# Second DMA-transposed column piece per tile, adjacency loads in halves, and a rebalanced step schedule across the engines

A Trainium2 kernel in raw Bass, reviewed for correctness before it was run.

## The reference

~~~python
import numpy as np
import jax
import jax.numpy as jnp
def _softmax(x, axis=-1):
    return jax.nn.softmax(x, axis=axis)
def _gelu(x):
    return jax.nn.gelu(x, approximate=True)
def _silu(x):
    return jax.nn.silu(x)
def _sigmoid(x):
    return jax.nn.sigmoid(x)
def _layernorm(x, axis=-1, eps=1e-05):
    m = jnp.mean(x, axis=axis, keepdims=True)
    v = jnp.var(x, axis=axis, keepdims=True)
    return (x - m) / jnp.sqrt(v + eps)
def _scatter_add(tgt, idx, src, axis=0):
    return tgt.at[idx].add(src)
def _segment_sum(src, seg, n):
    return jax.ops.segment_sum(src, seg, n)
kernel_name = 'mk_adj_resnorm_d1_adj_r2_4f5836'
def setup_inputs(seed: int=0):
    np.random.seed(seed)
    _w = jnp.asarray
    def _rec_inputs():
        import jax
        import jax.numpy as jnp
        _gk = jax.random.key(seed)
        x = -0.0005207 + 1.001 * jax.random.normal(jax.random.fold_in(_gk, 1), (4096, 128), jnp.float32)
        _a = jax.random.bernoulli(jax.random.fold_in(_gk, 2), 0.000976562, (4096, 4096))
        _a = jnp.logical_or(_a, jnp.swapaxes(_a, -1, -2))
        _a = jnp.logical_or(_a, jnp.eye(4096, dtype=bool))
        adj = _a.astype(jnp.int32)
        return (x, adj)
    x, adj = _rec_inputs()
    def _L0_gnn_setup():
        import math
        import jax, jax.numpy as jnp
        import numpy as np
        N = 4096
        F_IN = 128
        F_OUT = 128
        key = jax.random.key(seed)
        ks = jax.random.split(key, 9)
        s = 1.0 / math.sqrt(F_IN)
        return {'x': jax.random.normal(ks[0], (N, F_IN), dtype=jnp.float32), 'adj': jax.random.randint(ks[1], (N, N), 0, 2, dtype=jnp.int32), 'Wq': jax.random.uniform(ks[2], (F_OUT, F_IN), jnp.float32, -s, s), 'bq': jax.random.uniform(ks[3], (F_OUT,), jnp.float32, -s, s), 'Wk': jax.random.uniform(ks[4], (F_OUT, F_IN), jnp.float32, -s, s), 'bk': jax.random.uniform(ks[5], (F_OUT,), jnp.float32, -s, s), 'Wv': jax.random.uniform(ks[6], (F_OUT, F_IN), jnp.float32, -s, s), 'bv': jax.random.uniform(ks[7], (F_OUT,), jnp.float32, -s, s)}
    _L0_gnn_all = _L0_gnn_setup()
    _L0_gnn_in = {k: v for k, v in _L0_gnn_all.items() if k in ('Wq', 'bq', 'Wk', 'bk', 'Wv', 'bv')}
    del _L0_gnn_all
    return {'x': x, 'adj': adj, 'L0_gnn_Wq': _L0_gnn_in['Wq'], 'L0_gnn_bq': _L0_gnn_in['bq'], 'L0_gnn_Wk': _L0_gnn_in['Wk'], 'L0_gnn_bk': _L0_gnn_in['bk'], 'L0_gnn_Wv': _L0_gnn_in['Wv'], 'L0_gnn_bv': _L0_gnn_in['bv']}
def reference(x, adj, L0_gnn_Wq, L0_gnn_bq, L0_gnn_Wk, L0_gnn_bk, L0_gnn_Wv, L0_gnn_bv):
    import jax
    import jax.numpy as jnp
    def _L0_gnn_ref(x, adj, Wq, bq, Wk, bk, Wv, bv):
        import math
        import jax, jax.numpy as jnp
        import numpy as np
        N = 4096
        F_IN = 128
        F_OUT = 128
        q = x @ Wq.T + bq
        k = x @ Wk.T + bk
        v = x @ Wv.T + bv
        d = q.shape[-1]
        scores = q @ k.T / jnp.sqrt(jnp.asarray(d, q.dtype))
        neg = jnp.asarray(-9000000000000000.0, scores.dtype)
        scores = jnp.where(adj > 0, scores, neg)
        attention = jax.nn.softmax(scores, axis=-1)
        att = attention @ v
        return jax.nn.elu(att)
    x = _layernorm(x + _L0_gnn_ref(x, adj, L0_gnn_Wq, L0_gnn_bq, L0_gnn_Wk, L0_gnn_bk, L0_gnn_Wv, L0_gnn_bv), axis=-1)
    return x
_drawn_inputs = setup_inputs
def setup_inputs(seed=0):
    import zlib
    import numpy as np
    out = dict(_drawn_inputs(seed))
    spreads = {}
    factors = {'L0_gnn_bq': 8.0, 'L0_gnn_bk': 8.0}
    for name, (base, spread) in spreads.items():
        noise = np.random.default_rng([zlib.crc32(name.encode()), seed]).standard_normal(out[name].shape)
        drawn = base * np.exp(spread * noise) if base else spread * noise
        out[name] = jnp.asarray(drawn.astype(out[name].dtype))
    for name, factor in factors.items():
        out[name] = (out[name] * factor).astype(out[name].dtype)
    return out
~~~

## The kernel before

This version passed the check below.

~~~python
import math
from contextlib import ExitStack
import concourse.bass as bass
from concourse import mybir
ALU = mybir.AluOpType
ACT = mybir.ActivationFunctionType
AX_X = mybir.AxisListType.X
F32 = mybir.dt.float32
F16 = mybir.dt.float16
I32 = mybir.dt.int32
P = 128
STEPS = 8
BANK = 512
PIECE = 2 * BANK
MASKED = -9000000000000000.0
EPS = 1e-5
LOG_P_SCALE = 15.0 * math.log(2.0)
DMA_COLS = (PIECE,)
BY_DMA = len(DMA_COLS)
FIRST_PE = sum(DMA_COLS) // BANK
PE_GROUPS = STEPS - FIRST_PE
T_AT = {2: 4, 3: 5, 4: 6, 5: 7, 6: 8, 7: 9}
PV_ORDER = (2, 3, 4, 5, 6, 0, 7, 1)
POOL_OPS = 11
HAS_ATT, HAS_Y, HAS_MEAN = 2, 5, 6
def attention_kernel(nc, x, adj, wq, bq, wk, bk, wv, bv, out):
    N, D = x.shape
    TILES = N // P
    PIECES = N // PIECE
    BLOCKS = BANK // P
    SCALE = float(D) ** -0.5
    VW = 2 * D + 2
    assert D == P and N == STEPS * BANK and TILES % 2 == 0
    with ExitStack() as ctx:
        def sb(name, shape, dt):
            return ctx.enter_context(nc.sbuf_tensor(name, shape, dt))
        def psum(name, shape):
            return ctx.enter_context(nc.psum_tensor(name, shape, F32))
        def sem(name):
            return ctx.enter_context(nc.semaphore(name))
        ps_scores = [psum(f"ps_scores{n}", [P, PIECE]) for n in range(2)]
        ps_t = [psum(f"ps_t{n}", [P, BANK]) for n in range(2)]
        ps_out = [psum(f"ps_out{n}", [P, BANK]) for n in range(2)]
        x_rows = sb("x_rows", [P, TILES, D], F32)
        x_t = sb("x_t", [P, N], F32)
        w_rows = sb("w_rows", [P, 3, D], F32)
        w_t = sb("w_t", [P, 3, D], F32)
        b_cols = sb("b_cols", [P, 2], F32)
        bv_rows = sb("bv_rows", [P, D], F32)
        ident = sb("ident", [P, P], F32)
        q_hi = sb("q_hi", [P, N], F16)
        q_lo = sb("q_lo", [P, N], F16)
        k_hi = sb("k_hi", [P, N], F16)
        k_lo = sb("k_lo", [P, N], F16)
        v_parts = sb("v_parts", [P, TILES, VW], F16)
        v_sb = sb("v_sb", [P, 2, BLOCKS, D], F32)
        adj_sb = [sb(f"adj{n}", [P, N], I32) for n in range(2)]
        mask_sb = [a[:, :].bitcast(F32) for a in adj_sb]
        s_sb = [sb(f"scores{n}", [P, N], F32) for n in range(2)]
        max_parts = sb("max_parts", [P, 2, PIECES], F32)
        neg_max = sb("neg_max", [P, 2], F32)
        p_hi = sb("p_hi", [P, PE_GROUPS, BANK], F16)
        p_lo = sb("p_lo", [P, PE_GROUPS, BANK], F16)
        p_rows = [sb(f"p_rows{c}", [P, 2 * DMA_COLS[c]], F16) for c in range(BY_DMA)]
        p_turned = [[sb(f"p_turned{c}_{n}", [P, 2 * DMA_COLS[c] // P, P], F16) for n in range(2)] for c in range(BY_DMA)]
        max_raw = sb("max_raw", [P, 2], F32)
        recip = sb("recip", [P, 2], F32)
        att2 = sb("att2", [P, 2, 2 * D], F32)
        att_sum = sb("att_sum", [P, 2, D], F32)
        att = sb("att", [P, 2, D], F32)
        neg = sb("neg", [P, 2, D], F32)
        pos = sb("pos", [P, 2, D], F32)
        exp_neg = sb("exp_neg", [P, 2, D], F32)
        res = sb("res", [P, 2, D], F32)
        y = sb("y", [P, 2, D], F32)
        act_junk = sb("act_junk", [P, D], F32)
        y_sum = sb("y_sum", [P, 2], F32)
        neg_mean = sb("neg_mean", [P, 2], F32)
        sq_sum = sb("sq_sum", [P, 2], F32)
        var = sb("var", [P, 2], F32)
        rstd = sb("rstd", [P, 2], F32)
        stat_consts = sb("stat_consts", [P, 5], F32)
        expm1 = sb("expm1", [P, 2, D], F32)
        var_eps = sb("var_eps", [P, 2], F32)
        centred = sb("centred", [P, 2, D], F32)
        y_out = sb("y_out", [P, 2, D], F32)
        w_in = sem("w_in")
        b_in = sem("b_in")
        bv_in = sem("bv_in")
        x_in = [sem(f"x_in{n}") for n in range(4)]
        consts_set = sem("consts_set")
        ident_set = sem("ident_set")
        wt_ready = sem("wt_ready")
        wt_copied = sem("wt_copied")
        xt_ready = sem("xt_ready")
        xt_copied = sem("xt_copied")
        proj_ready = sem("proj_ready")
        proj_hi = sem("proj_hi")
        proj_lo = sem("proj_lo")
        v_ready = sem("v_ready")
        v_copied = sem("v_copied")
        v_lo = sem("v_lo")
        adj_in = [[sem(f"adj_in{n}_{c}") for c in range(PIECES)] for n in range(2)]
        mask_ready = sem("mask_ready")
        scores_ready = sem("scores_ready")
        masked_ready = sem("masked_ready")
        max_found = sem("max_found")
        max_ready = sem("max_ready")
        exp_done = sem("exp_done")
        pt_ready = sem("pt_ready")
        phi_ready = sem("phi_ready")
        plo_ready = sem("plo_ready")
        masking_begun = sem("masking_begun")
        turn_begun = sem("turn_begun")
        rows_hi = sem("rows_hi")
        rows_lo = sem("rows_lo")
        turned = [sem(f"turned{c}") for c in range(BY_DMA)]
        pv_done = sem("pv_done")
        recip_ready = sem("recip_ready")
        att_ready = sem("att_ready")
        relu_ready = sem("relu_ready")
        expneg_ready = sem("expneg_ready")
        ysum_ready = sem("ysum_ready")
        sqsum_ready = sem("sqsum_ready")
        pool_done = sem("pool_done")
        stored = [sem(f"stored{n}") for n in range(2)]
        x_tiled = x.rearrange("(t p) d -> p t d", p=P)
        adj_tiled = adj.rearrange("(t p) m -> t p m", p=P)
        out_tiled = out.rearrange("(t p) d -> t p d", p=P)
        XQ = TILES // 4
        def ps_xt(g):
            return ps_scores[g // 2 % 2][:, g % 2 * BANK:(g % 2 + 1) * BANK]
        ps_proj = ps_t + ps_out
        proj = [("q", 0, 3)] + [("k", g, g % 4) for g in range(STEPS)]
        AHEAD = len(proj)
        proj += [("q", g, g % 2) for g in range(1, STEPS)]
        def q_at(t):
            return [AHEAD + t - 4] if 0 <= t - 4 < STEPS - 1 else []
        def v_at(t):
            return [t - 1] if 0 <= t - 1 < STEPS else []
        def user_before(n):
            return max([m + 1 for m in range(n) if proj[m][2] == proj[n][2]], default=0)
        def last_user(bank):
            return 1 + max(n for n, p in enumerate(proj) if p[2] == bank)
        def ps_v(g):
            return ps_out[g % 2]
        def pv_count(i, g):
            return STEPS * i + PV_ORDER.index(g) + 1
        def exp_count(i, c):
            return PIECES * i + c + 1
        def bank_of(s, g):
            return (PE_GROUPS * s + g - FIRST_PE) % 2
        block = ctx.enter_context(nc.Block())
        @block.sync
        def _(sp):
            for n in range(4):
                if n == 1:
                    sp.dma_start(w_rows[:, 1, :], wk).then_inc(w_in, 16)
                    sp.dma_start(w_rows[:, 0, :], wq).then_inc(w_in, 16)
                    sp.dma_start(w_rows[:, 2, :], wv).then_inc(w_in, 16)
                sp.dma_start(x_rows[:, n * XQ:(n + 1) * XQ, :], x_tiled[:, n * XQ:(n + 1) * XQ, :]).then_inc(x_in[n], 16)
            def load_piece(i, slot, c, first):
                if not first:
                    sp.wait_ge(masked_ready, PIECES * (i - 2) + c + 1)
                cols = slice(c * PIECE, (c + 1) * PIECE)
                sp.dma_start(adj_sb[slot][:, cols], adj_tiled[i, :, cols]).then_inc(adj_in[slot][c], 16)
            def load(i, slot):
                for c in range(PIECES):
                    load_piece(i, slot, c, True)
            def store(i, slot):
                sp.wait_ge(pool_done, POOL_OPS * (i + 1))
                sp.dma_start(out_tiled[i], y_out[:, slot, :]).then_inc(stored[slot], 16)
            def turn(i, s, c):
                sp.wait_ge(rows_lo, BY_DMA * i + c + 1)
                sp.sem_inc(turn_begun, 1)
                sp.dma_start_transpose(p_turned[c][s][:, :, :], p_rows[c][:, :]).then_inc(turned[c], 16)
            def period(p, n, head=True, turns=True, stores=True, loads=True):
                if head:
                    load_piece(p + 1, 1 - n, 3, False)
                if stores:
                    store(p - 4, n)
                if loads:
                    load_piece(p + 2, n, 0, False)
                if loads:
                    load_piece(p + 2, n, 1, False)
                if turns:
                    turn(p - 1, 1 - n, 0)
                if loads:
                    load_piece(p + 2, n, 2, False)
            load(0, 0)
            load(1, 1)
            period(0, 0, head=False, turns=False, stores=False)
            period(1, 1, stores=False)
            period(2, 0, stores=False)
            period(3, 1, stores=False)
            with sp.Fori(2, TILES // 2 - 1) as pair:
                for n in range(2):
                    period(2 * pair + n, n)
            period(TILES - 2, 0, loads=False)
            period(TILES - 1, 1, head=False, loads=False)
            period(TILES, 0, head=False, loads=False)
            period(TILES + 1, 1, head=False, turns=False, loads=False)
            for i in range(TILES - 2, TILES):
                store(i, i % 2)
            for n in range(2):
                sp.wait_ge(stored[n], 16 * (TILES // 2))
        @block.gpsimd
        def _(pool):
            nc.gpsimd.memset(ident[:, :], 0.0).then_inc(consts_set, 1)
            for n, value in enumerate((-1.0 / D, 1.0 / D, EPS, -0.5, -1.0)):
                nc.gpsimd.memset(stat_consts[:, n:n + 1], value).then_inc(consts_set, 1)
            nc.gpsimd.memset(v_parts[:, :, 2 * D:VW], 1.0).then_inc(consts_set, 1)
            pool.wait_ge(consts_set, 7)
            nc.gpsimd.affine_select(out=ident[:, :], in_=ident[:, :], compare_op=ALU.not_equal, fill=1.0,
                                    base=0, pattern=[[-1, P]], channel_multiplier=1).then_inc(ident_set, 1)
            for g in range(STEPS):
                rows = slice(g * BLOCKS, (g + 1) * BLOCKS)
                pool.wait_ge(v_copied, 2 * g + 2)
                nc.gpsimd.tensor_tensor(v_parts[:, rows, 0:D], v_sb[:, g % 2], v_parts[:, rows, D:2 * D],
                                        ALU.subtract).then_inc(v_lo, 1)
            def low_rows(i, s, c):
                pool.wait_ge(rows_hi, BY_DMA * i + c + 1)
                w = DMA_COLS[c]
                nc.gpsimd.tensor_tensor(p_rows[c][:, w:], s_sb[s][:, c * PIECE:c * PIECE + w], p_rows[c][:, 0:w],
                                        ALU.subtract).then_inc(rows_lo, 1)
            def finish_y(i, s, first):
                base = POOL_OPS * i
                if not first:
                    pool.wait_ge(stored[s], 8 * (i - s))
                pool.wait_ge(att_ready, i + 1)
                nc.gpsimd.tensor_tensor(att_sum[:, s, :], att2[:, s, 0:D], att2[:, s, D:2 * D], ALU.add).then_inc(pool_done, 1)
                pool.wait_ge(pool_done, base + 1)
                nc.gpsimd.tensor_tensor(att[:, s, :], att_sum[:, s, :], bv_rows[:, :], ALU.add).then_inc(pool_done, 1)
                pool.wait_ge(relu_ready, 2 * i + 1)
                nc.gpsimd.tensor_tensor(res[:, s, :], pos[:, s, :], x_rows[:, bass.ds(i, 1), :], ALU.add).then_inc(pool_done, 1)
                pool.wait_ge(expneg_ready, i + 1)
                nc.gpsimd.tensor_tensor(expm1[:, s, :], exp_neg[:, s, :], stat_consts[:, 4:5].to_broadcast([P, D]),
                                        ALU.add).then_inc(pool_done, 1)
                pool.wait_ge(pool_done, base + 4)
                nc.gpsimd.tensor_tensor(y[:, s, :], res[:, s, :], expm1[:, s, :], ALU.add).then_inc(pool_done, 1)
            def finish_norm(i, s):
                one = slice(s, s + 1)
                base = POOL_OPS * i
                pool.wait_ge(ysum_ready, i + 1)
                nc.gpsimd.tensor_tensor(neg_mean[:, one], y_sum[:, one], stat_consts[:, 0:1], ALU.mult).then_inc(pool_done, 1)
                pool.wait_ge(pool_done, base + 6)
                nc.gpsimd.tensor_tensor(centred[:, s, :], y[:, s, :], neg_mean[:, one].to_broadcast([P, D]),
                                        ALU.add).then_inc(pool_done, 1)
                pool.wait_ge(sqsum_ready, i + 1)
                nc.gpsimd.tensor_tensor(var[:, one], sq_sum[:, one], stat_consts[:, 1:2], ALU.mult).then_inc(pool_done, 1)
                pool.wait_ge(pool_done, base + 8)
                nc.gpsimd.tensor_tensor(var_eps[:, one], var[:, one], stat_consts[:, 2:3], ALU.add).then_inc(pool_done, 1)
                pool.wait_ge(pool_done, base + 9)
                nc.gpsimd.tensor_tensor(rstd[:, one], var_eps[:, one], stat_consts[:, 3:4], ALU.pow).then_inc(pool_done, 1)
                pool.wait_ge(pool_done, base + 10)
                nc.gpsimd.tensor_tensor(y_out[:, s, :], centred[:, s, :], rstd[:, one].to_broadcast([P, D]),
                                        ALU.mult).then_inc(pool_done, 1)
            def period(p, n, has_rows=True, has_end=True, first=False):
                if has_end:
                    finish_y(p - 3, 1 - n, first)
                if has_rows:
                    low_rows(p - 1, 1 - n, 0)
                if has_end:
                    finish_norm(p - 3, 1 - n)
            period(1, 1, has_end=False)
            period(2, 0, has_end=False)
            pool.wait_ge(bv_in, 16)
            period(3, 1, first=True)
            period(4, 0, first=True)
            period(5, 1)
            with pool.Fori(3, TILES // 2) as pair:
                for n in range(2):
                    period(2 * pair + n, n)
            period(TILES, 0)
            period(TILES + 1, 1, has_rows=False)
            period(TILES + 2, 0, has_rows=False)
        @block.scalar
        def _(act):
            act.dma_start(b_cols[:, 0:1], bq.rearrange("(p a) -> p a", a=1)).then_inc(b_in, 16)
            act.dma_start(b_cols[:, 1:2], bk.rearrange("(p a) -> p a", a=1)).then_inc(b_in, 16)
            act.dma_start(bv_rows[:, :], bv.rearrange("(a d) -> a d", a=1).to_broadcast([P, D])).then_inc(bv_in, 16)
            def copy_x(g):
                act.wait_ge(xt_ready, g + 1)
                nc.scalar.activation(x_t[:, g * BANK:(g + 1) * BANK], ps_xt(g), ACT.Copy).then_inc(xt_copied, 1)
            def high_of_projection(n):
                which, g, bank = proj[n]
                cols = slice(g * BANK, (g + 1) * BANK)
                act.wait_ge(proj_ready, n + 1)
                if which == "k":
                    ins = nc.scalar.activation(k_hi[:, cols], ps_proj[bank][:, :], ACT.Identity, bias=b_cols[:, 1:2])
                else:
                    ins = nc.scalar.activation(q_hi[:, cols], ps_proj[bank][:, :], ACT.Identity, bias=b_cols[:, 0:1])
                ins.then_inc(proj_hi, 1)
            def copy_v(g):
                act.wait_ge(v_ready, g + 1)
                if g >= 2:
                    act.wait_ge(v_lo, g - 1)
                v = ps_v(g)[:, :].rearrange("p (b d) -> p b d", d=D)
                nc.scalar.activation(v_sb[:, g % 2], v, ACT.Copy).then_inc(v_copied, 1)
                nc.scalar.activation(v_parts[:, g * BLOCKS:(g + 1) * BLOCKS, D:2 * D], v, ACT.Copy).then_inc(v_copied, 1)
            copy_x(0)
            copy_x(1)
            act.wait_ge(wt_ready, 1)
            nc.scalar.activation(w_t[:, :, :], ps_t[0][:, 0:3 * D].rearrange("p (n d) -> p n d", d=D), ACT.Copy).then_inc(wt_copied, 1)
            act.wait_ge(b_in, 16 * 2)
            for g in range(2, STEPS + 2):
                if g < STEPS:
                    copy_x(g)
                if g == 2:
                    high_of_projection(0)
                high_of_projection(g - 1)
            def exp_piece(i, s, c):
                if c == 0:
                    act.wait_ge(max_ready, i + 1)
                cols = slice(c * PIECE, (c + 1) * PIECE)
                nc.scalar.activation(s_sb[s][:, cols], s_sb[s][:, cols], ACT.Exp,
                                     bias=neg_max[:, s:s + 1]).then_inc(exp_done, 1)
            def high_part(i, s, g, first):
                k = g - FIRST_PE
                act.wait_ge(pt_ready, PE_GROUPS * i + k + 1)
                if not first:
                    act.wait_ge(pv_done, pv_count(i - 1, g))
                nc.scalar.activation(p_hi[:, k, :], ps_t[bank_of(s, g)][:, :], ACT.Copy).then_inc(phi_ready, 1)
            def high_rows(i, s, c, first):
                w = DMA_COLS[c]
                act.wait_ge(exp_done, exp_count(i, c))
                if not first:
                    act.wait_ge(turned[c], 16 * i)
                nc.scalar.activation(p_rows[c][:, 0:w], s_sb[s][:, c * PIECE:c * PIECE + w], ACT.Copy).then_inc(rows_hi, 1)
            def attention(i, s):
                act.wait_ge(recip_ready, i + 1)
                nc.scalar.activation(att2[:, s, :], ps_out[s][:, 0:2 * D], ACT.Copy, scale=recip[:, s:s + 1]).then_inc(att_ready, 1)
            def elu_exp(i, s):
                act.wait_ge(pool_done, POOL_OPS * i + HAS_ATT)
                nc.scalar.activation(pos[:, s, :], att[:, s, :], ACT.Relu).then_inc(relu_ready, 1)
                nc.scalar.activation(neg[:, s, :], att[:, s, :], ACT.Relu, scale=-1.0).then_inc(relu_ready, 1)
                act.wait_ge(relu_ready, 2 * i + 2)
                nc.scalar.activation(exp_neg[:, s, :], neg[:, s, :], ACT.Exp, scale=-1.0).then_inc(expneg_ready, 1)
            def row_sum(i, s):
                act.wait_ge(pool_done, POOL_OPS * i + HAS_Y)
                nc.scalar.activation(act_junk[:, :], y[:, s, :], ACT.Copy, accum_out=y_sum[:, s:s + 1]).then_inc(ysum_ready, 1)
            def square_sum(i, s):
                act.wait_ge(pool_done, POOL_OPS * i + HAS_MEAN)
                nc.scalar.activation(act_junk[:, :], y[:, s, :], ACT.Square, bias=neg_mean[:, s:s + 1],
                                     accum_out=sq_sum[:, s:s + 1]).then_inc(sqsum_ready, 1)
            def period(p, n, has_1=True, has_2=True, has_3=True, warm=True):
                for j in range(STEPS):
                    if not warm:
                        for g in v_at(STEPS * p + j):
                            copy_v(g)
                        for m in q_at(STEPS * p + j):
                            high_of_projection(m)
                    if j == 0 and has_3:
                        attention(p - 3, 1 - n)
                    for g in range(FIRST_PE, STEPS):
                        if T_AT[g] + 1 == j + STEPS and has_2:
                            high_part(p - 2, n, g, not warm and p == 2)
                        if T_AT[g] + 1 == j and has_1:
                            high_part(p - 1, 1 - n, g, not warm and p == 1)
                    if j == 2 and has_1:
                        high_rows(p - 1, 1 - n, 0, not warm and p == 1)
                    if j % 2 == 1 and has_1:
                        exp_piece(p - 1, 1 - n, j // 2)
                    if j == 2 and has_3:
                        elu_exp(p - 3, 1 - n)
                    if j == 4 and has_3:
                        row_sum(p - 3, 1 - n)
                    if j == 6 and has_3:
                        square_sum(p - 3, 1 - n)
            period(0, 0, has_1=False, has_2=False, has_3=False, warm=False)
            period(1, 1, has_2=False, has_3=False, warm=False)
            period(2, 0, has_3=False, warm=False)
            period(3, 1)
            with act.Fori(2, TILES // 2) as pair:
                for n in range(2):
                    period(2 * pair + n, n)
            period(TILES, 0)
            period(TILES + 1, 1, has_1=False)
            period(TILES + 2, 0, has_1=False, has_2=False)
        @block.vector
        def _(dve):
            def low_of_projection(n):
                which, g, bank = proj[n]
                cols = slice(g * BANK, (g + 1) * BANK)
                dve.wait_ge(proj_hi, n + 1)
                if which == "k":
                    ins = nc.vector.scalar_tensor_tensor(out=k_lo[:, cols], in0=ps_proj[bank][:, :], scalar=b_cols[:, 1:2],
                                                         in1=k_hi[:, cols], op0=ALU.add, op1=ALU.subtract)
                else:
                    ins = nc.vector.scalar_tensor_tensor(out=q_lo[:, cols], in0=ps_proj[bank][:, :], scalar=b_cols[:, 0:1],
                                                         in1=q_hi[:, cols], op0=ALU.add, op1=ALU.subtract)
                ins.then_inc(proj_lo, 1)
            def mask_piece(i, s, c):
                cols = slice(c * PIECE, (c + 1) * PIECE)
                dve.wait_ge(adj_in[s][c], 8 * (i - s) + 16)
                nc.vector.tensor_scalar(mask_sb[s][:, cols], adj_sb[s][:, cols], 0.0, MASKED / SCALE,
                                        ALU.is_le, ALU.mult).then_inc(mask_ready, 1)
            def masked_piece(i, s, c, first):
                cols = slice(c * PIECE, (c + 1) * PIECE)
                if not first:
                    if c < BY_DMA:
                        dve.wait_ge(rows_lo, BY_DMA * (i - 2) + c + 1)
                    if 2 * c + 1 >= FIRST_PE:
                        dve.wait_ge(pt_ready, PE_GROUPS * (i - 2) + 2 * c + 2 - FIRST_PE)
                dve.wait_ge(mask_ready, PIECES * i + c + 1)
                dve.wait_ge(scores_ready, PIECES * i + c + 1)
                dve.sem_inc(masking_begun, 1)
                nc.vector.tensor_tensor_reduce(out=s_sb[s][:, cols], in0=ps_scores[c % 2][:, :], in1=mask_sb[s][:, cols],
                                               scale=SCALE, scalar=-3.0e38, op0=ALU.add, op1=ALU.max,
                                               accum_out=max_parts[:, s, c:c + 1]).then_inc(masked_ready, 1)
            def row_max(i, s):
                dve.wait_ge(masked_ready, PIECES * (i + 1))
                nc.vector.tensor_reduce(max_raw[:, s:s + 1], max_parts[:, s, :], AX_X, ALU.max,
                                        negate=True).then_inc(max_found, 1)
                dve.wait_ge(max_found, i + 1)
                nc.vector.tensor_scalar(neg_max[:, s:s + 1], max_raw[:, s:s + 1], LOG_P_SCALE, None,
                                        ALU.add).then_inc(max_ready, 1)
            def low_part(i, s, g):
                k = g - FIRST_PE
                dve.wait_ge(phi_ready, PE_GROUPS * i + k + 1)
                nc.vector.tensor_tensor(p_lo[:, k, :], ps_t[bank_of(s, g)][:, :], p_hi[:, k, :],
                                        ALU.subtract).then_inc(plo_ready, 1)
            def reciprocal(i, s):
                dve.wait_ge(pv_done, STEPS * (i + 1))
                nc.vector.reciprocal(recip[:, s:s + 1], ps_out[s][:, 2 * D:2 * D + 1]).then_inc(recip_ready, 1)
            def period(p, n, has_scores=True, has_1=True, has_2=True, warm=True, makes_mask=True):
                for j in range(STEPS):
                    if not warm:
                        for m in q_at(STEPS * p + j):
                            low_of_projection(m)
                    for g in range(FIRST_PE, STEPS):
                        if T_AT[g] + 1 == j + STEPS and has_2:
                            low_part(p - 2, n, g)
                        if T_AT[g] + 1 == j and has_1:
                            low_part(p - 1, 1 - n, g)
                    if j == 7 and has_2:
                        reciprocal(p - 2, n)
                    if j % 2 == 1 and has_scores:
                        masked_piece(p, n, j // 2, not warm and p < 2)
                        if makes_mask:
                            mask_piece(p + 1, 1 - n, j // 2)
                    if j == 7 and has_scores:
                        row_max(p, n)
            for n in range(AHEAD):
                low_of_projection(n)
                if n >= AHEAD - PIECES:
                    mask_piece(0, 0, n - AHEAD + PIECES)
            period(0, 0, has_1=False, has_2=False, warm=False)
            period(1, 1, has_2=False, warm=False)
            with dve.Fori(1, TILES // 2 - 1) as pair:
                for n in range(2):
                    period(2 * pair + n, n)
            period(TILES - 2, 0)
            period(TILES - 1, 1, makes_mask=False)
            period(TILES, 0, has_scores=False)
            period(TILES + 1, 1, has_scores=False, has_1=False)
        @block.tensor
        def _(pe):
            def project(n):
                which, g, bank = proj[n]
                if user_before(n):
                    pe.wait_ge(proj_lo, user_before(n))
                nc.tensor.matmul(ps_proj[bank][:, :], w_t[:, "qk".index(which), :], x_t[:, g * BANK:(g + 1) * BANK],
                                 start=True, stop=True).then_inc(proj_ready, 1)
            def project_v(g):
                if g < 2:
                    pe.wait_ge(proj_lo, last_user(2 + g))
                else:
                    pe.wait_ge(v_copied, 2 * g - 2)
                for b in range(BLOCKS):
                    t = g * BLOCKS + b
                    last = nc.tensor.matmul(ps_v(g)[:, b * D:(b + 1) * D], x_t[:, t * P:(t + 1) * P], w_t[:, 2, :],
                                            start=True, stop=True)
                last.then_inc(v_ready, 1)
            def transpose_x(g):
                if g % 2 == 0:
                    pe.wait_ge(x_in[g // 2], 16)
                if g >= 4:
                    pe.wait_ge(xt_copied, g - 3)
                for b in range(BLOCKS):
                    last = nc.tensor.transpose(ps_xt(g)[:, b * P:(b + 1) * P], x_rows[:, g * BLOCKS + b, :], ident[:, :])
                last.then_inc(xt_ready, 1)
            pe.wait_ge(ident_set, 1)
            transpose_x(0)
            transpose_x(1)
            pe.wait_ge(w_in, 16 * 3)
            for n in range(3):
                last = nc.tensor.transpose(ps_t[0][:, n * D:(n + 1) * D], w_rows[:, n, :], ident[:, :])
            last.then_inc(wt_ready, 1)
            for g in range(2, STEPS + 2):
                if g < STEPS:
                    transpose_x(g)
                if g == 2:
                    pe.wait_ge(wt_copied, 1)
                    pe.wait_ge(xt_copied, 1)
                    project(0)
                pe.wait_ge(xt_copied, g - 1)
                project(g - 1)
            def scores(i, j, first):
                c = j // 2
                place = ps_scores[c % 2][:, j % 2 * BANK:(j % 2 + 1) * BANK]
                cols = slice(j * BANK, (j + 1) * BANK)
                rows = bass.ds(i * P, P)
                if j % 2 == 0 and not (first and c < 2):
                    pe.wait_ge(masked_ready, PIECES * i + c - 1)
                if first:
                    pe.wait_ge(proj_lo, j + 2)
                nc.tensor.matmul(place, q_hi[:, rows], k_hi[:, cols], start=True, stop=False)
                nc.tensor.matmul(place, q_hi[:, rows], k_lo[:, cols], start=False, stop=False)
                last = nc.tensor.matmul(place, q_lo[:, rows], k_hi[:, cols], start=False, stop=True)
                if j % 2 == 1:
                    last.then_inc(scores_ready, 1)
            def transposes(i, s, g, first):
                k = g - FIRST_PE
                bank = bank_of(s, g)
                pe.wait_ge(exp_done, exp_count(i, g // 2))
                if first and k < 2:
                    pe.wait_ge(proj_lo, last_user(bank))
                else:
                    pe.wait_ge(plo_ready, PE_GROUPS * i + k - 1)
                for b in range(BLOCKS):
                    kb = g * BLOCKS + b
                    last = nc.tensor.transpose(ps_t[bank][:, b * P:(b + 1) * P], s_sb[s][:, kb * P:(kb + 1) * P], ident[:, :])
                last.then_inc(pt_ready, 1)
            def values(i, s, g, first):
                if g >= FIRST_PE:
                    pe.wait_ge(plo_ready, PE_GROUPS * i + g - FIRST_PE + 1)
                elif g % 2 == 0 or pv_count(0, g - 1) > pv_count(0, g):
                    pe.wait_ge(turned[g // 2], 16 * i + 16)
                if g == PV_ORDER[0] and not first:
                    pe.wait_ge(att_ready, i - 1)
                if first:
                    pe.wait_ge(v_copied, 2 * STEPS)
                    pe.wait_ge(v_lo, STEPS)
                for b in range(BLOCKS):
                    k = g * BLOCKS + b
                    if g >= FIRST_PE:
                        high = p_hi[:, g - FIRST_PE, b * P:(b + 1) * P]
                        low = p_lo[:, g - FIRST_PE, b * P:(b + 1) * P]
                    else:
                        high = p_turned[g // 2][s][:, g % 2 * BLOCKS + b, :]
                        low = p_turned[g // 2][s][:, DMA_COLS[g // 2] // P + g % 2 * BLOCKS + b, :]
                    nc.tensor.matmul(ps_out[s][:, 0:2 * D + 1], high, v_parts[:, k, 0:2 * D + 1],
                                     start=(g == PV_ORDER[0] and b == 0), stop=False)
                    last = nc.tensor.matmul(ps_out[s][:, D:2 * D + 1], low, v_parts[:, k, D:2 * D + 1],
                                            start=False, stop=(g == PV_ORDER[-1] and b == BLOCKS - 1))
                last.then_inc(pv_done, 1)
            def period(p, n, has_scores=True, has_1=True, has_2=True, warm=True):
                for j in range(STEPS):
                    if has_scores:
                        scores(p, j, not warm and p == 0)
                    if not warm:
                        for g in v_at(STEPS * p + j):
                            project_v(g)
                        for m in q_at(STEPS * p + j):
                            project(m)
                    for g in range(FIRST_PE, STEPS):
                        if T_AT[g] == j + STEPS and has_2:
                            transposes(p - 2, n, g, False)
                        if T_AT[g] == j and has_1:
                            transposes(p - 1, 1 - n, g, not warm)
                    if j < 7 and has_2:
                        values(p - 2, n, PV_ORDER[j + 1], False)
                    if j == 7 and has_1:
                        values(p - 1, 1 - n, PV_ORDER[0], not warm)
            period(0, 0, has_1=False, has_2=False, warm=False)
            period(1, 1, has_2=False, warm=False)
            pe.wait_ge(proj_lo, len(proj))
            pe.wait_ge(v_lo, STEPS)
            period(2, 0)
            period(3, 1)
            with pe.Fori(2, TILES // 2) as pair:
                for n in range(2):
                    period(2 * pair + n, n)
            period(TILES, 0, has_scores=False)
            period(TILES + 1, 1, has_scores=False, has_1=False)
_INS = ["x", "adj", "L0_gnn_Wq", "L0_gnn_bq", "L0_gnn_Wk", "L0_gnn_bk", "L0_gnn_Wv", "L0_gnn_bv"]
def kernel(**inputs):
    import numpy as _np
    import concourse.bacc as _bacc
    from concourse.bass_utils import run_bass_kernel_spmd as _run
    nc = _bacc.Bacc("TRN2", target_bir_lowering=False, num_devices=1)
    arrays, args = {}, []
    for name in _INS:
        a = _np.ascontiguousarray(inputs[name])
        arrays[f"in_{name}_dram"] = a
        args.append(nc.dram_tensor(f"in_{name}_dram", a.shape, mybir.dt.from_np(a.dtype), kind="ExternalInput").ap())
    out = nc.dram_tensor("out_0_dram", inputs["x"].shape, F32, kind="ExternalOutput").ap()
    attention_kernel(nc, *args, out)
    r = _run(nc, [arrays], core_ids=[0])
    return r.results[0]["out_0_dram"]
~~~

## The change

The change moves a second 1024-column piece of each probability tile from TensorE transposes to the DMA transpose, so `FIRST_PE` becomes 4 and only four 512-column groups still go through PSUM. Adjacency rows now arrive as two 2048-column halves instead of four pieces, which makes the DMAs larger and fewer. Mask making, the row maximum, the reciprocal, the value matmuls and the Pool epilogue are placed at new steps or in a new order, so that the next tile's scores are served first and Pool's low-part work fits between the epilogue pieces.

~~~diff
--- before.py
+++ after.py
@@ -14,14 +14,14 @@
 PIECE = 2 * BANK
 MASKED = -9000000000000000.0
 EPS = 1e-5
 LOG_P_SCALE = 15.0 * math.log(2.0)
-DMA_COLS = (PIECE,)
+DMA_COLS = (PIECE, PIECE)
 BY_DMA = len(DMA_COLS)
 FIRST_PE = sum(DMA_COLS) // BANK
 PE_GROUPS = STEPS - FIRST_PE
-T_AT = {2: 4, 3: 5, 4: 6, 5: 7, 6: 8, 7: 9}
-PV_ORDER = (2, 3, 4, 5, 6, 0, 7, 1)
+T_AT = {4: 6, 5: 7, 6: 8, 7: 10}
+PV_ORDER = (4, 5, 6, 0, 1, 7, 2, 3)
 POOL_OPS = 11
 HAS_ATT, HAS_Y, HAS_MEAN = 2, 5, 6
 def attention_kernel(nc, x, adj, wq, bq, wk, bk, wv, bv, out):
     N, D = x.shape
@@ -99,9 +99,9 @@
         proj_lo = sem("proj_lo")
         v_ready = sem("v_ready")
         v_copied = sem("v_copied")
         v_lo = sem("v_lo")
-        adj_in = [[sem(f"adj_in{n}_{c}") for c in range(PIECES)] for n in range(2)]
+        adj_in = [[sem(f"adj_in{n}_{h}") for h in range(2)] for n in range(2)]
         mask_ready = sem("mask_ready")
         scores_ready = sem("scores_ready")
         masked_ready = sem("masked_ready")
         max_found = sem("max_found")
@@ -158,49 +158,47 @@
                     sp.dma_start(w_rows[:, 1, :], wk).then_inc(w_in, 16)
                     sp.dma_start(w_rows[:, 0, :], wq).then_inc(w_in, 16)
                     sp.dma_start(w_rows[:, 2, :], wv).then_inc(w_in, 16)
                 sp.dma_start(x_rows[:, n * XQ:(n + 1) * XQ, :], x_tiled[:, n * XQ:(n + 1) * XQ, :]).then_inc(x_in[n], 16)
-            def load_piece(i, slot, c, first):
+            def load_half(i, slot, h, first):
                 if not first:
-                    sp.wait_ge(masked_ready, PIECES * (i - 2) + c + 1)
-                cols = slice(c * PIECE, (c + 1) * PIECE)
-                sp.dma_start(adj_sb[slot][:, cols], adj_tiled[i, :, cols]).then_inc(adj_in[slot][c], 16)
+                    sp.wait_ge(masked_ready, PIECES * (i - 2) + 2 * h + 2)
+                cols = slice(2 * h * PIECE, 2 * (h + 1) * PIECE)
+                sp.dma_start(adj_sb[slot][:, cols], adj_tiled[i, :, cols]).then_inc(adj_in[slot][h], 16)
             def load(i, slot):
-                for c in range(PIECES):
-                    load_piece(i, slot, c, True)
+                for h in range(2):
+                    load_half(i, slot, h, True)
             def store(i, slot):
                 sp.wait_ge(pool_done, POOL_OPS * (i + 1))
                 sp.dma_start(out_tiled[i], y_out[:, slot, :]).then_inc(stored[slot], 16)
             def turn(i, s, c):
                 sp.wait_ge(rows_lo, BY_DMA * i + c + 1)
                 sp.sem_inc(turn_begun, 1)
                 sp.dma_start_transpose(p_turned[c][s][:, :, :], p_rows[c][:, :]).then_inc(turned[c], 16)
-            def period(p, n, head=True, turns=True, stores=True, loads=True):
+            def period(p, n, head=True, turns_0=True, turns_1=True, stores=True, loads=True):
+                if turns_1:
+                    turn(p - 2, n, 1)
                 if head:
-                    load_piece(p + 1, 1 - n, 3, False)
+                    load_half(p + 1, 1 - n, 1, False)
                 if stores:
                     store(p - 4, n)
-                if loads:
-                    load_piece(p + 2, n, 0, False)
-                if loads:
-                    load_piece(p + 2, n, 1, False)
-                if turns:
+                if turns_0:
                     turn(p - 1, 1 - n, 0)
                 if loads:
-                    load_piece(p + 2, n, 2, False)
+                    load_half(p + 2, n, 0, False)
             load(0, 0)
             load(1, 1)
-            period(0, 0, head=False, turns=False, stores=False)
-            period(1, 1, stores=False)
+            period(0, 0, head=False, turns_0=False, turns_1=False, stores=False)
+            period(1, 1, turns_1=False, stores=False)
             period(2, 0, stores=False)
             period(3, 1, stores=False)
             with sp.Fori(2, TILES // 2 - 1) as pair:
                 for n in range(2):
                     period(2 * pair + n, n)
             period(TILES - 2, 0, loads=False)
             period(TILES - 1, 1, head=False, loads=False)
             period(TILES, 0, head=False, loads=False)
-            period(TILES + 1, 1, head=False, turns=False, loads=False)
+            period(TILES + 1, 1, head=False, turns_0=False, loads=False)
             for i in range(TILES - 2, TILES):
                 store(i, i % 2)
             for n in range(2):
                 sp.wait_ge(stored[n], 16 * (TILES // 2))
@@ -222,47 +220,56 @@
                 pool.wait_ge(rows_hi, BY_DMA * i + c + 1)
                 w = DMA_COLS[c]
                 nc.gpsimd.tensor_tensor(p_rows[c][:, w:], s_sb[s][:, c * PIECE:c * PIECE + w], p_rows[c][:, 0:w],
                                         ALU.subtract).then_inc(rows_lo, 1)
-            def finish_y(i, s, first):
-                base = POOL_OPS * i
-                if not first:
-                    pool.wait_ge(stored[s], 8 * (i - s))
+            def finish_att(i, s):
                 pool.wait_ge(att_ready, i + 1)
                 nc.gpsimd.tensor_tensor(att_sum[:, s, :], att2[:, s, 0:D], att2[:, s, D:2 * D], ALU.add).then_inc(pool_done, 1)
-                pool.wait_ge(pool_done, base + 1)
+                pool.wait_ge(pool_done, POOL_OPS * i + 1)
                 nc.gpsimd.tensor_tensor(att[:, s, :], att_sum[:, s, :], bv_rows[:, :], ALU.add).then_inc(pool_done, 1)
+            def finish_y(i, s):
+                base = POOL_OPS * i
                 pool.wait_ge(relu_ready, 2 * i + 1)
                 nc.gpsimd.tensor_tensor(res[:, s, :], pos[:, s, :], x_rows[:, bass.ds(i, 1), :], ALU.add).then_inc(pool_done, 1)
                 pool.wait_ge(expneg_ready, i + 1)
                 nc.gpsimd.tensor_tensor(expm1[:, s, :], exp_neg[:, s, :], stat_consts[:, 4:5].to_broadcast([P, D]),
                                         ALU.add).then_inc(pool_done, 1)
                 pool.wait_ge(pool_done, base + 4)
                 nc.gpsimd.tensor_tensor(y[:, s, :], res[:, s, :], expm1[:, s, :], ALU.add).then_inc(pool_done, 1)
-            def finish_norm(i, s):
+            def finish_mean(i, s):
                 one = slice(s, s + 1)
                 base = POOL_OPS * i
                 pool.wait_ge(ysum_ready, i + 1)
                 nc.gpsimd.tensor_tensor(neg_mean[:, one], y_sum[:, one], stat_consts[:, 0:1], ALU.mult).then_inc(pool_done, 1)
                 pool.wait_ge(pool_done, base + 6)
                 nc.gpsimd.tensor_tensor(centred[:, s, :], y[:, s, :], neg_mean[:, one].to_broadcast([P, D]),
                                         ALU.add).then_inc(pool_done, 1)
+            def finish_norm(i, s, first):
+                one = slice(s, s + 1)
+                base = POOL_OPS * i
                 pool.wait_ge(sqsum_ready, i + 1)
                 nc.gpsimd.tensor_tensor(var[:, one], sq_sum[:, one], stat_consts[:, 1:2], ALU.mult).then_inc(pool_done, 1)
                 pool.wait_ge(pool_done, base + 8)
                 nc.gpsimd.tensor_tensor(var_eps[:, one], var[:, one], stat_consts[:, 2:3], ALU.add).then_inc(pool_done, 1)
                 pool.wait_ge(pool_done, base + 9)
                 nc.gpsimd.tensor_tensor(rstd[:, one], var_eps[:, one], stat_consts[:, 3:4], ALU.pow).then_inc(pool_done, 1)
                 pool.wait_ge(pool_done, base + 10)
+                if not first:
+                    pool.wait_ge(stored[s], 8 * (i - s))
                 nc.gpsimd.tensor_tensor(y_out[:, s, :], centred[:, s, :], rstd[:, one].to_broadcast([P, D]),
                                         ALU.mult).then_inc(pool_done, 1)
             def period(p, n, has_rows=True, has_end=True, first=False):
                 if has_end:
-                    finish_y(p - 3, 1 - n, first)
+                    finish_att(p - 3, 1 - n)
                 if has_rows:
                     low_rows(p - 1, 1 - n, 0)
                 if has_end:
-                    finish_norm(p - 3, 1 - n)
+                    finish_y(p - 3, 1 - n)
+                    finish_mean(p - 3, 1 - n)
+                if has_rows:
+                    low_rows(p - 1, 1 - n, 1)
+                if has_end:
+                    finish_norm(p - 3, 1 - n, first)
             period(1, 1, has_end=False)
             period(2, 0, has_end=False)
             pool.wait_ge(bv_in, 16)
             period(3, 1, first=True)
@@ -349,24 +356,26 @@
                         for g in v_at(STEPS * p + j):
                             copy_v(g)
                         for m in q_at(STEPS * p + j):
                             high_of_projection(m)
-                    if j == 0 and has_3:
-                        attention(p - 3, 1 - n)
                     for g in range(FIRST_PE, STEPS):
                         if T_AT[g] + 1 == j + STEPS and has_2:
                             high_part(p - 2, n, g, not warm and p == 2)
                         if T_AT[g] + 1 == j and has_1:
                             high_part(p - 1, 1 - n, g, not warm and p == 1)
                     if j == 2 and has_1:
                         high_rows(p - 1, 1 - n, 0, not warm and p == 1)
+                    if j == 6 and has_1:
+                        high_rows(p - 1, 1 - n, 1, not warm and p == 1)
                     if j % 2 == 1 and has_1:
                         exp_piece(p - 1, 1 - n, j // 2)
-                    if j == 2 and has_3:
+                    if j == 1 and has_3:
+                        attention(p - 3, 1 - n)
+                    if j == 3 and has_3:
                         elu_exp(p - 3, 1 - n)
-                    if j == 4 and has_3:
+                    if j == 5 and has_3:
                         row_sum(p - 3, 1 - n)
-                    if j == 6 and has_3:
+                    if j == 7 and has_3:
                         square_sum(p - 3, 1 - n)
             period(0, 0, has_1=False, has_2=False, has_3=False, warm=False)
             period(1, 1, has_2=False, has_3=False, warm=False)
             period(2, 0, has_3=False, warm=False)
@@ -391,9 +400,9 @@
                                                          in1=q_hi[:, cols], op0=ALU.add, op1=ALU.subtract)
                 ins.then_inc(proj_lo, 1)
             def mask_piece(i, s, c):
                 cols = slice(c * PIECE, (c + 1) * PIECE)
-                dve.wait_ge(adj_in[s][c], 8 * (i - s) + 16)
+                dve.wait_ge(adj_in[s][c // 2], 8 * (i - s) + 16)
                 nc.vector.tensor_scalar(mask_sb[s][:, cols], adj_sb[s][:, cols], 0.0, MASKED / SCALE,
                                         ALU.is_le, ALU.mult).then_inc(mask_ready, 1)
             def masked_piece(i, s, c, first):
                 cols = slice(c * PIECE, (c + 1) * PIECE)
@@ -432,20 +441,22 @@
                         if T_AT[g] + 1 == j + STEPS and has_2:
                             low_part(p - 2, n, g)
                         if T_AT[g] + 1 == j and has_1:
                             low_part(p - 1, 1 - n, g)
+                    if j % 2 == 1 and has_scores:
+                        masked_piece(p, n, j // 2, not warm and p < 2)
+                    if j == 7 and has_scores:
+                        row_max(p, n)
                     if j == 7 and has_2:
                         reciprocal(p - 2, n)
-                    if j % 2 == 1 and has_scores:
-                        masked_piece(p, n, j // 2, not warm and p < 2)
-                        if makes_mask:
-                            mask_piece(p + 1, 1 - n, j // 2)
-                    if j == 7 and has_scores:
-                        row_max(p, n)
+                    if j == 1 and has_scores:
+                        mask_piece(p, n, 3)
+                    if j in (3, 5, 7) and makes_mask:
+                        mask_piece(p + 1, 1 - n, j // 2 - 1)
             for n in range(AHEAD):
                 low_of_projection(n)
-                if n >= AHEAD - PIECES:
-                    mask_piece(0, 0, n - AHEAD + PIECES)
+                if n > AHEAD - PIECES:
+                    mask_piece(0, 0, n - AHEAD + PIECES - 1)
             period(0, 0, has_1=False, has_2=False, warm=False)
             period(1, 1, has_2=False, warm=False)
             with dve.Fori(1, TILES // 2 - 1) as pair:
                 for n in range(2):
@@ -544,9 +555,9 @@
                                      start=(g == PV_ORDER[0] and b == 0), stop=False)
                     last = nc.tensor.matmul(ps_out[s][:, D:2 * D + 1], low, v_parts[:, k, D:2 * D + 1],
                                             start=False, stop=(g == PV_ORDER[-1] and b == BLOCKS - 1))
                 last.then_inc(pv_done, 1)
-            def period(p, n, has_scores=True, has_1=True, has_2=True, warm=True):
+            def period(p, n, has_scores=True, has_1=True, has_2=True, warm=True, first=False):
                 for j in range(STEPS):
                     if has_scores:
                         scores(p, j, not warm and p == 0)
                     if not warm:
@@ -558,17 +569,15 @@
                         if T_AT[g] == j + STEPS and has_2:
                             transposes(p - 2, n, g, False)
                         if T_AT[g] == j and has_1:
                             transposes(p - 1, 1 - n, g, not warm)
-                    if j < 7 and has_2:
-                        values(p - 2, n, PV_ORDER[j + 1], False)
-                    if j == 7 and has_1:
-                        values(p - 1, 1 - n, PV_ORDER[0], not warm)
+                    if has_2:
+                        values(p - 2, n, PV_ORDER[j], first)
             period(0, 0, has_1=False, has_2=False, warm=False)
             period(1, 1, has_2=False, warm=False)
             pe.wait_ge(proj_lo, len(proj))
             pe.wait_ge(v_lo, STEPS)
-            period(2, 0)
+            period(2, 0, first=True)
             period(3, 1)
             with pe.Fori(2, TILES // 2) as pair:
                 for n in range(2):
                     period(2 * pair + n, n)
~~~

## The check

The check is the build for the chip, then a run in the instruction-level simulator with its race detector on. The run must end, and the outputs must be finite and agree with the reference within bounds. The ways it can end:

A. it passes
B. a data race: two accesses to the same memory (SBUF, PSUM or DRAM) that nothing orders, a PSUM bank conflict among them
C. a semaphore race: a wait that different increments can meet, or an increment or clear that is not ordered with a wait and can change what the wait sees
D. deadlock or hang: instructions wait on each other for ever, whether the build finds the cycle, the simulator stops, or the run times out
E. NaN or inf turns up in an output or on the way
F. wrong values: finite, but they differ from the reference by more than the check allows
G. a read of memory that was never written or still holds another tile's data, or an access out of bounds
H. the build refuses the kernel: no space, an operand or instruction that the hardware rules do not allow, or a check of the builder such as low-precision accumulation
I. the chip stops the program with an error

## The review, before the run

Notation: period p computes the scores of tile p, the exponentials of p-1, the values of p-2 and the epilogue of p-3. TILES is 32, PIECES 4, PE_GROUPS 4.

**Checked and found safe**
- `ps_t`: `bank_of` reduces to k % 2. `transposes` waits `plo_ready >= 4*i + k - 1`, which is the low part of the bank's previous user. The order 4, 5, 6, 7 is the same on PE, ACT and DVE.
- `p_hi`/`p_lo`: `high_part` waits `pv_count(i - 1, g)`, and `low_part` follows through `phi_ready`.
- `s_sb`: pieces 0 and 1 wait `rows_lo >= 2*(i-2)+c+1`. Pieces 2 and 3 wait `pt_ready` at +2 and +4. These cover every reader of the old tile.
- `p_rows[c]`: `high_rows` waits `turned[c] >= 16*i`, so transposes that share `turned[c]` are serial.
- `p_turned[c][s]`: `values(p-2, 3)` is now issued after `scores(p, 7)`, so `scores_ready` no longer protects this buffer. ACT runs `attention(p-2)` at j=1 of period p+1, behind `recip_ready` and so behind the full `pv_done`. `high_rows(p, ·)` comes later, at j=2 and j=6. The next turn is therefore ordered.
- `ps_out`: the first group waits `att_ready >= i-1`. Tile 0 has the `v_copied` and `v_lo` waits through `first=True`.
- `neg_max`: its rewrite follows `pt_ready` for all of tile p-2, hence all of that tile's exponentials.
- Pool still makes 11 increments per tile, so `HAS_ATT`, `HAS_Y` and `HAS_MEAN` still match. The `stored` wait now stands directly before the only write of `y_out`.
- SP: half loads cover tiles 2 to 31 for both halves, and turns cover 0 to 31 for both pieces. `load_half` waits for both masked pieces of its half.
- Steady state: each engine's waits reach back to earlier points of the schedule, and no cycle appears.
- SBUF comes to about 197 KiB per partition. The Trainium skill's SBUF page gives about 208 KiB usable. PSUM is still exactly 8 banks.
- `mask_ready`: tile i's pieces 0 to 2 are made in period i-1 and piece 3 at j=1 of period i. The prologue makes 0 to 2 of tile 0, so the counts agree.

**Least trusted place: the end of the DVE schedule**

The old code made masks inside `if j % 2 == 1 and has_scores:`, so a drain period with `has_scores=False` made none. The new line stands alone:

`if j in (3, 5, 7) and makes_mask: mask_piece(p + 1, 1 - n, j // 2 - 1)`

`makes_mask` defaults to True, and the drain calls are unchanged: `period(TILES, 0, has_scores=False)` and `period(TILES + 1, 1, has_scores=False, has_1=False)`. Only period TILES-1 passes `makes_mask=False`.

In period 32 at j=3, DVE therefore calls `mask_piece(33, 1, 0)`. It executes `dve.wait_ge(adj_in[s][c // 2], 8 * (i - s) + 16)`, which needs `adj_in[1][0] >= 8*32 + 16 = 272`. Slot 1 receives half 0 of tiles 1, 3, …, 31. That is 16 loads of 16, so the semaphore ends at 256 and no tile 33 is ever loaded.

DVE stops there for good. It never reaches `low_part(31, 4)` or `reciprocal(30)` at j=7:
- `plo_ready` stays at 124, and PE stops in period 33 at `transposes(31, 6)`, which needs 125.
- ACT stops at `high_part(31, 6)`, before `attention(30)`.
- Pool waits for `att_ready` of tile 30.
- SP waits in `store(30)`.

The rows of tiles 30 and 31 are never written, and the run cannot end. No race, bad value or uninitialised read shows up before this point. The wait is an ordinary semaphore wait on a count that never comes, so it should show as a simulator stall.

Chances: A 2%, B 2%, C 1%, D 92%, E 0%, F 1%, G 0%, H 2%, I 0%.

Forecast: D

## The result

The version deadlocked.

~~~text
DeadlockException: Deadlock detected!
simulate(): machine quiescent with 35 timeline(s) still parked — deadlock:
  core 0 I-1280: parked on SemWait { wait: SyncWait { sync_type: semaphore, id: 121, ant_name: Some("adj_in1_0"), wait_mode: sem_ge_imm, wait_value: Some(272), wait_reg: None }, receive_overhead_ns: 7 }
  core 0 I-1282: parked on DeviceAcquire { device: Engine { engine: DVE, component: WAIT_STAGE }, role: OTHER, parts: DeviceParts { mask: 65535, mode: 0 } }
  core 0 I-1284: parked on DeviceAcquire { device: Engine { engine: DVE, component: WAIT_STAGE }, role: OTHER, parts: DeviceParts { mask: 65535, mode: 0 } }
  core 0 I-1286: parked on DeviceAcquire { device: Engine { engine: DVE, component: WAIT_STAGE }, role: OTHER, parts: DeviceParts { mask: 65535, mode: 0 } }
  core 0 I-1288: parked on DeviceAcquire { device: Engine { engine: DVE, component: WAIT_STAGE }, role: OTHER, parts: DeviceParts { mask: 65535, mode: 0 } }
  core 0 I-1290: parked on DeviceAcquire { device: Engine { engine: DVE, component: WAIT_STAGE }, role: OTHER, parts: DeviceParts { mask: 65535, mode: 0 } }
  core 0 I-1292: parked on DeviceAcquire { device: Engine { engine: DVE, component: WAIT_STAGE }, role: OTHER, parts: DeviceParts { mask: 65535, mode: 0 } }
  core 0 I-1294: parked on DeviceAcquire { device: Engine { engine: DVE, component: WAIT_STAGE }, role: OTHER, parts: DeviceParts { mask: 65535, mode: 0 } }
  core 0 I-1296: parked on DeviceAcquire { device: Engine { engine: DVE, component: WAIT_STAGE }, role: OTHER, parts: DeviceParts { mask: 65535, mode: 0 } }
  core 0 I-2189: parked on DeviceAcquire { device: Engine { engine: PE, component: WAIT_STAGE }, role: OTHER, parts: DeviceParts { mask: 65535, mode: 0 } }
  core 0 I-2189: parked on SemWait { wait: SyncWait { sync_type: semaphore, id: 131, ant_name: Some("plo_ready"), wait_mode: sem_ge_imm, wait_value: Some(125), wait_reg: None }, receive_overhead_ns: 29 }
  core 0 I-2190: parked on DeviceAcquire { device: Engine { engine: PE, component: WAIT_STAGE }, role: OTHER, parts: DeviceParts { mask: 65535, mode: 0 } }
  core 0 I-2191: parked on DeviceAcquire { device: Engine { engine: PE, component: WAIT_STAGE }, role: OTHER, parts: DeviceParts { mask: 65535, mode: 0 } }
  core 0 I-2192: parked on DeviceAcquire { device: Engine { engine: PE, component: WAIT_STAGE }, role: OTHER, parts: DeviceParts { mask: 65535, mode: 0 } }
  core 0 I-2194: parked on DeviceAcquire { device: Engine { engine: PE, component: WAIT_STAGE }, role: OTHER, parts: DeviceParts 
~~~

## The repair

A later version passed the same check. Against the failing version:

~~~diff
--- before.py
+++ after.py
@@ -450,7 +450,7 @@
                         reciprocal(p - 2, n)
                     if j == 1 and has_scores:
                         mask_piece(p, n, 3)
-                    if j in (3, 5, 7) and makes_mask:
+                    if j in (3, 5, 7) and has_scores and makes_mask:
                         mask_piece(p + 1, 1 - n, j // 2 - 1)
             for n in range(AHEAD):
                 low_of_projection(n)
~~~

## Why

**The fault.** The mask step lost one of its two conditions. The old code made masks inside `if j % 2 == 1 and has_scores:`, followed by `if makes_mask:`, so a period without scores made none. The change put them in a statement of their own:

`if j in (3, 5, 7) and makes_mask:`

`makes_mask` defaults to True. Only `period(TILES - 1, 1, makes_mask=False)` turns it off. The two drain calls, `period(TILES, 0, has_scores=False)` and `period(TILES + 1, 1, has_scores=False, has_1=False)`, were left as they were, and now they ask for masks of tiles that do not exist.

**The arithmetic.** TILES is 32. In DVE's period 32, with n = 0, step j = 3 first runs `low_part(30, 0, 7)` and then `mask_piece(33, 1, 0)`. That call executes `dve.wait_ge(adj_in[s][c // 2], 8 * (i - s) + 16)` with s = 1, c = 0 and i = 33, so it needs 8·32 + 16 = 272 on `adj_in1_0`. This is the first parked wait in the tool's message.

SP raises that semaphore only in `load_half` for slot 1, half 0. The tiles are 1, which `load(1, 1)` loads, and the odd ones from 3 to 31, loaded in SP's odd periods 1 to 29. That makes 16 loads of 16, or 256. SP has no later load of that half, so no instruction can supply the missing 16.

**How the rest stops.** This is not a cycle. DVE waits for an increment that is nowhere in the program, and the other engines then wait for DVE.

- DVE has completed 31 tiles of four low parts, so `plo_ready` stands at 124. The 125th increment belongs to `low_part(31, 1, 4)` at j = 7 of period 32, which follows the parked wait in DVE's code.
- PE reaches `transposes(31, 1, 6, False)` at j = 0 of period 33. It waits for 4·31 + 2 − 1 = 125, which is the printed `plo_ready` line.
- By the code, ACT then lacks `pt_ready` 127 at `high_part(31, 1, 6, …)`, which stands before `attention(30, 0)`. Pool lacks `att_ready` 31, and SP stops in `store(30, 0)`. The printed message breaks off before any line for these three engines, so their places are derived and not shown.

**The repair.** Its only changed line adds `has_scores` to the condition. Periods 32 and 33 now make no masks. Periods 0 to 30 still make pieces 0 to 2 of the next tile, and `if j == 1 and has_scores:` makes piece 3 in periods 0 to 31. With the three pieces of tile 0 made in the prologue, each of the 32 tiles gets four.

This is a cure, since the impossible calls are gone and no needed mask is lost. The version with this line passed the same check, and the diff shows no other difference. The larger adjacency loads, the second DMA-turned piece, `T_AT`, `PV_ORDER` and the Pool reordering all remain in it, so none of them caused the failure.

Passing `makes_mask=False` in both drain calls should serve as well (not run). Doing it only in `period(TILES, …)` would not: period 33 would call `mask_piece(34, 0, 0)`, which needs 8·34 + 16 = 288 on `adj_in[0][0]`, where the loads again end at 256.

## On a chip

It would hang a chip too: by the code, the count on `adj_in1_0` ends at 256 and DVE needs 272, whatever the timing. The Trainium skill's page Debugging Trainium Hangs lists unsatisfiable semaphore waits as a cause of kernel hangs and describes the execution timeout that follows. No chip run is shown.

## The review in hindsight

The review was right. The step that decided it was to compare the guards of the moved statement before and after, and then to read the drain calls with their defaults: "`makes_mask` defaults to True, and the drain calls are unchanged". It then set the demand against the supply, 272 against 256 on `adj_in[1][0]`, and the tool printed that very wait. The derived stop of PE, a wait for `plo_ready` to reach 125, also matches a printed line; the count of 124 itself is not printed.

The places given for ACT, Pool and SP agree with the code, but the message breaks off before it could confirm them. One omission, which does not affect the forecast: period 33 holds impossible calls of its own, the first of them `mask_piece(34, 0, 0)`. It matters to anyone who mends only the first drain call.

## What to carry to other kernels

When a statement moves out of a nested condition, list every condition it stood under and check that each is kept or made needless at every call, default arguments included. In a software pipeline, walk the prologue and drain calls apart from the steady loop, since work for the next tile must stop one period early and stay stopped. For each wait in the drain, set the number it asks for against the total that all increments in the program can reach.
